# A change to a kernel

A Trainium2 kernel in Tile. Each change is traced through the code before it is run; then its result is given, and at the end why.

## The inputs

From the reference program:

~~~python
kernel_name = 'mk_seq_preln_d2_jaxref_r8_3889a9'
~~~

The reference program's inputs, by name, type and shape:

~~~text
L0_attn_x: float32 [4, 512, 256]
L0_attn_w_project: float32 [768, 256]
L0_attn_w_out: float32 [256, 256]
L0_ffn_router_w: float32 [2048, 256]
L0_ffn_router_b: float32 [2048]
L0_ffn_expert_w: float32 [8, 256, 256]
L0_ffn_expert_b: float32 [8, 256]
L1_attn_w_qkv: float32 [3072, 256]
L1_attn_w_proj: float32 [256, 2048]
L1_ffn_gate_W_packed: int32 [2048, 128]
L1_ffn_gate_scales: float32 [2048, 8]
L1_ffn_up_W_packed: int32 [2048, 128]
L1_ffn_up_scales: float32 [2048, 8]
L1_ffn_down_W_packed: int32 [256, 1024]
L1_ffn_down_scales: float32 [256, 64]
~~~

## The kernel

This version passes the check below. Parts that the changes do not touch are left out, as marked.

~~~python
from contextlib import ExitStack
import concourse.bass as bass
import concourse.tile as tile
from concourse import mybir
from concourse._compat import with_exitstack
from concourse.masks import make_identity
F32 = mybir.dt.float32
BF16 = mybir.dt.bfloat16
I32 = mybir.dt.int32
AF = mybir.ActivationFunctionType
ALU = mybir.AluOpType
AX = mybir.AxisListType
PSUM = bass.MemoryType.PSUM
P = 128
HID = 256
NS, NB = 4, 512
NT = 16
NC = 4
NBLK = 4
EPS = 1e-5
NEG = -1.0e30
NH0 = 16
NE = 8
NKV, HPK = 4, 4
SCALE1 = 1.0 / (128.0**0.5)
NJ = 8
# ... lines 27 to 45 left out
):
    nc = tc.nc
    const = ctx.enter_context(tc.tile_pool(name="const", bufs=1))
    xres = const.tile([P, NT, HID], F32, name="xres")
    def load_x(j):
        nc.sync.dma_start(
            out=xres[:, 4 * j : 4 * j + 4, :], in_=x[:, 4 * j : 4 * j + 4, :]
        )
    for t, eng in ((0, nc.sync), (2, nc.scalar)):
        eng.dma_start(out=xres[:, t : t + 2, :], in_=x[:, t : t + 2, :])
    in_order = ctx.enter_context(ExitStack())
    order = {mybir.EngineType.PE, mybir.EngineType.DVE, mybir.EngineType.Pool}
    in_order.enter_context(tc.manual_schedule(engines=order))
    ident = const.tile([P, P], F32, name="ident")
    make_identity(nc, ident)
    eps_t = const.tile([P, 1], F32, name="eps_t")
    nc.vector.memset(eps_t, EPS)
    half_t = const.tile([P, 1], F32, name="half_t")
    nc.vector.memset(half_t, 0.5)
    minus_12 = const.tile([P, 1], F32, name="minus_12")
    nc.vector.memset(minus_12, -12.0)
    last_16 = const.tile([P, 1], F32, name="last_16")
    nc.vector.tensor_scalar(last_16, ident[:, P - 1 : P], 16.0, None, ALU.mult)
    mask32 = const.tile([P, 32], F32, name="mask32")
    nc.vector.tensor_reduce(
        mask32, ident.rearrange("p (t b) -> p b t", b=32), AX.X, ALU.add
    )
    fold8 = const.tile([P, 8], F32, name="fold8")
    nc.vector.tensor_reduce(
        fold8, ident.rearrange("p (t b) -> p b t", b=8), AX.X, ALU.add
    )
    mask8 = const.tile([P, NS, 8], F32, name="mask8")
    nc.vector.tensor_copy(mask8, fold8.unsqueeze(1).to_broadcast([P, NS, 8]))
    dn = ctx.enter_context(ExitStack())
    ps_dn = dn.enter_context(tc.tile_pool(name="dn", bufs=2, space=PSUM))
    w_ffn0 = ctx.enter_context(ExitStack())
    wa = w_ffn0.enter_context(tc.tile_pool(name="w_ffn0", bufs=1, side="right"))
    rw = wa.tile([P, 2, NE, HID], F32, name="rw")
    ew = wa.tile([P, 2, NE, HID], F32, name="ew")
    b1 = w_ffn0.enter_context(tc.tile_pool(name="f0_1", bufs=1, side="right"))
    b2 = w_ffn0.enter_context(tc.tile_pool(name="f0_2", bufs=2, side="right"))
    slot = 0
    def need(engine, cost, gap=0, cond=None):
        return engine, cost, gap, cond
    class Stream:
        def __init__(self, gen, first=None):
            self.gen, self.last = gen, slot
            self.next = first or next(gen, None)
        def ready(self, left):
            if self.next is None:
                return False
            engine, cost, gap, cond = self.next
            return left[engine] > 0 and slot >= self.last + gap and (cond is None or cond())
        def go(self):
            engine, cost = self.next[:2]
            self.last = slot
            self.next = next(self.gen, None)
            return engine, cost
    streams = []
    left = {"PE": 0.0, "DVE": 0.0}
    def fill(**budget):
        nonlocal slot
        slot += 1
        for engine, b in budget.items():
            left[engine] = min(left[engine], 0.0) + b
        again = True
        while again:
            again = False
            for stream in list(streams):
                while stream.ready(left):
                    engine, cost = stream.go()
                    left[engine] -= cost
                    again = True
                if stream.next is None:
                    streams.remove(stream)
    def rsqrt_guess(out, var, pool, n):
        v = pool.tile([P, 4], F32, tag="rs_v", name=f"rs_v{n}")
        i = pool.tile([P, 4], I32, tag="rs_i", name=f"rs_i{n}")
        nc.vector.tensor_scalar(v, var, EPS, None, ALU.add)
        nc.vector.tensor_scalar(i, v.bitcast(I32), 1, None, ALU.logical_shift_right)
        nc.vector.tensor_scalar(
            out.bitcast(I32), i, -1.0, float(0x5F3759DF), ALU.mult, ALU.add
        )
        return v
    def rsqrt_steps(eng, out, v, pool, n):
        u = pool.tile([P, 4], F32, tag="rs_u", name=f"rs_u{n}")
        w = pool.tile([P, 4], F32, tag="rs_w", name=f"rs_w{n}")
        eng.tensor_tensor(u, out, out, ALU.mult)
        eng.tensor_tensor(u, u, v, ALU.mult)
        eng.tensor_scalar(w, u, 0.375, -1.25, ALU.mult, ALU.add)
        eng.tensor_tensor(w, w, u, ALU.mult)
        eng.tensor_scalar(w, w, 1.875, None, ALU.add)
        eng.tensor_tensor(out, out, w, ALU.mult)
        eng.tensor_tensor(u, out, out, ALU.mult)
        eng.tensor_tensor(u, u, v, ALU.mult)
        eng.tensor_scalar(u, u, -0.5, 1.5, ALU.mult, ALU.add)
        eng.tensor_tensor(out, out, u, ALU.mult)
    normed = []
    def norm_pieces(j, pool, small, out, deinterleave=False, eng=None, cond=None):
        yield need("DVE", 1.0, cond=lambda: not normed and (cond is None or cond()))
        normed.append(j)
        st = small.tile([P, 4, 6], F32, tag="ln_st", name=f"ln_st{j}")
        mv = small.tile([P, 4, 2], F32, tag="ln_mv", name=f"ln_mv{j}")
        rs = small.tile([P, 4], F32, tag="ln_rs", name=f"ln_rs{j}")
        for t in range(4):
            if t == 2:
                yield need("DVE", 1.0)
            nc.vector.bn_stats(st[:, t, :], xres[:, 4 * j + t, :])
            nc.vector.bn_aggr(mv[:, t, :], st[:, t, :])
        eng = eng or nc.gpsimd
        yield need("DVE", 0.6 if eng is nc.gpsimd else 2.6)
        v = rsqrt_guess(rs, mv[:, :, 1], small, j)
        rsqrt_steps(eng, rs, v, small, j)
        xn = pool.tile([P, 4, HID], F32, tag="xn", name=f"xn{j}")
        for t in range(4):
            if t % 2 == 0:
                yield need("DVE", 0.9, 2 if not t and eng is nc.gpsimd else 0)
            src, dst = xres[:, 4 * j + t, :], xn[:, t, :]
            if deinterleave:
                src = src.rearrange("p (k two) -> p two k", two=2)
                dst = dst.rearrange("p (two k) -> p two k", two=2)
            nc.vector.tensor_scalar(
                dst, src, mv[:, t, 0:1], rs[:, t : t + 1], ALU.subtract, ALU.mult
            )
        out.append(xn)
    def layernorm(j, pool, small, deinterleave=False):
        out = []
        for _ in norm_pieces(j, pool, small, out, deinterleave, nc.vector):
            pass
        normed.clear()
        return out[0]
    def transposed(xn, hc, ps_pool, tag, name):
        ps = ps_pool.tile([P, 4, P], F32, tag=tag, name=name)
        for t in range(4):
            nc.tensor.transpose(ps[:, t, :], xn[:, t, hc * P : (hc + 1) * P], ident)
        return ps
    def normed_T(j, pool, small, ps_pool, tag, deinterleave=False, out_pool=None):
        xn = layernorm(j, pool, small, deinterleave)
        xT = (out_pool or pool).tile([P, 2, 512], F32, tag="xT", name=f"xT{j}")
        for hc in range(2):
            ps = transposed(xn, hc, ps_pool, tag, f"xT_ps{j}_{hc}")
            nc.scalar.copy(xT[:, hc, :], ps.rearrange("p t q -> p (t q)"))
        return xT
    def add_residual(g, ps):
        nc.vector.tensor_tensor(xres[:, g, :], xres[:, g, :], ps, ALU.add)
    xTs = {}
    def dense(ps, g, w, pair):
        xT = xTs[g // 4]
        for hc in range(2):
            nc.tensor.matmul(
                ps, lhsT=xT[:, hc, (g % 4) * P : (g % 4 + 1) * P],
                rhs=w[:, hc, 2 * pair : 2 * pair + 2, :].rearrange("p e o -> p (e o)"),
                start=hc == 0, stop=hc == 1,
            )
    loaded, folded = {}, set()
    def fold_pieces():
        for i, w in enumerate((rw, ew)):
            for c in range(4):
                yield need(
                    "DVE", 1.4,
                    cond=lambda i=i, c=c: slot >= max(loaded.get((i, c), slot) + 3, 8),
                )
                ps = ps_dn.tile([P, 2, HID], F32, tag="dn", name=f"fold{i}_{c}")
                nc.tensor.matmul(
                    ps.rearrange("p e o -> p (e o)"), lhsT=sel[:, 4 * i + c, :], rhs=bp,
                    start=True, stop=True,
                )
                for hc in range(2):
                    to = w[:, hc, 2 * c : 2 * c + 2]
                    nc.vector.tensor_tensor(to, to, ps, ALU.add)
                folded.add((i, c))
    logits, weights, halves = {}, {}, {}
    products_left = 8 * NT
    def hidden_pieces(b):
        out = []
        done = (4 * b - 5, 1)
        yield from norm_pieces(
            b, b1, b2, out, eng=None if b else nc.vector, cond=lambda: b < 2 or done in halves
        )
        xT = b2.tile([P, 2, 512], F32, tag="xT", name=f"xT{b}")
        for hc in range(2):
            yield need("PE", 0.5, 1 - hc)
            ps = transposed(out[0], hc, ps_dn, "dn", f"xT_ps{b}_{hc}")
            ps = ps.rearrange("p t q -> p (t q)")
            if hc:
                nc.scalar.activation(xT[:, hc, :], ps, AF.Identity, bias=last_16)
            else:
                nc.scalar.copy(xT[:, hc, :], ps)
        normed.clear()
        xTs[b] = xT
    def logit_pieces():
        nonlocal products_left
        for g in range(NT):
            for pair in range(4):
                yield need(
                    "PE", 1.85,
                    cond=lambda g=g, pair=pair, at=(g - 0.9 + 0.22 * pair if g > 1 else 0.0):
                    g // 4 in xTs and (0, pair) in folded and (g < 2 or g - 2 in weights) and made() >= at,
                )
                if not pair:
                    lg = b2.tile([P, NE, HID], F32, tag="lg", name=f"lg{g}")
                ps = ps_dn.tile([P, 512], F32, tag="dn", name=f"lg_ps{g}_{pair}")
                dense(ps, g, rw, pair)
                products_left -= 1
                nc.scalar.copy(
                    lg[:, 2 * pair : 2 * pair + 2, :].rearrange("p e o -> p (e o)"), ps
                )
            logits[g] = lg, slot
    def result_pieces():
        nonlocal products_left
        for h in range(NT):
            for pair in range(4):
                yield need(
                    "PE", 1.85,
                    cond=lambda h=h, pair=pair: (1, pair) in folded
                    and h in weights and weights[h][1] < slot
                    and (pair < 2 or (h, 0) in added) and (pair or not h or (h - 1, 1) in added)
                    and (made() >= h + 1 + 0.22 * pair or not logits),
                )
                c = weights[h][0]
                if pair % 2 == 0:
                    part = b1.tile([P, 4, HID], F32, tag="part", name=f"part{h}_{pair}")
                ps = ps_dn.tile([P, 2, HID], F32, tag="dn", name=f"eo{h}_{pair}")
                dense(ps.rearrange("p e o -> p (e o)"), h, ew, pair)
                products_left -= 1
                for i in range(2):
                    e = 2 * pair + i
                    nc.scalar.mul(part[:, e % 4], ps[:, i], c[:, e : e + 1])
                if pair % 2:
                    halves[h, pair // 2] = part, slot
    steps_made = 0
    def made():
        return steps_made / 17
    def counted(pieces):
        nonlocal steps_made
        for piece in pieces:
            yield piece
            steps_made += 1
    added = set()
    def addition_pieces():
        for g in range(NT):
            for half in range(2):
                yield need(
                    "DVE", 1.55,
                    cond=lambda k=(g, half): k in halves and halves[k][1] < slot,
                )
                part = halves[g, half][0]
                tt = nc.vector.tensor_tensor
                tt(part[:, 0:2], part[:, 0:2], part[:, 2:4], ALU.add)
                tt(part[:, 0], part[:, 0], part[:, 1], ALU.add)
                tt(xres[:, g, :], xres[:, g, :], part[:, 0], ALU.add)
                added.add((g, half))
    def weight_pieces():
        tt, stt = nc.vector.tensor_tensor, nc.vector.scalar_tensor_tensor
        for g in range(NT):
            yield need("DVE", 1.25, cond=lambda: g in logits and logits[g][1] < slot)
            d = logits[g][0]
            hi4 = b1.tile([P, 4, HID], F32, tag="hi4", name=f"hi4_{g}")
            lo4 = b1.tile([P, 4, HID], F32, tag="lo4", name=f"lo4_{g}")
            m2 = b1.tile([P, HID], F32, tag="m2", name=f"m2_{g}")
            gap = b1.tile([P, HID], F32, tag="gap", name=f"gap_{g}")
            th = b1.tile([P, HID], F32, tag="th", name=f"th_{g}")
            w1 = b1.tile([P, HID], F32, tag="w1", name=f"w1_{g}")
            c1 = b2.tile([P, NE], F32, tag="c1", name=f"c1_{g}")
            sums = b2.tile([P, NE + 1], F32, tag="sums", name=f"sums_{g}")
            tt(hi4, d[:, 0:4], d[:, 4:8], ALU.max)
            yield need("DVE", 1.25)
            tt(lo4, d[:, 0:4], d[:, 4:8], ALU.min)
            yield need("DVE", 1.4)
            lo2, hi2 = lo4[:, 0:2], lo4[:, 2:4]
            tt(lo2, lo2, lo4[:, 2:4], ALU.max)
            tt(hi2, hi4[:, 0:2], hi4[:, 2:4], ALU.max)
            yield need("DVE", 1.4)
            tt(hi4[:, 0:2], hi4[:, 0:2], hi4[:, 2:4], ALU.min)
            tt(lo2, lo2, hi4[:, 0:2], ALU.max)
            yield need("DVE", 1.7)
            tt(gap, hi2[:, 0], hi2[:, 1], ALU.min)
            tt(m2, lo2[:, 0], lo2[:, 1], ALU.max)
            tt(m2, m2, gap, ALU.max)
            tt(gap, hi2[:, 0], hi2[:, 1], ALU.max)
            tt(gap, gap, m2, ALU.subtract)
            nc.scalar.activation(th, gap, AF.Tanh, scale=0.5)
            nc.scalar.activation(w1, th, AF.Identity, bias=half_t, scale=0.5)
            for e in (0, 4):
                yield need("DVE", 1.25)
                tt(
                    d[:, e : e + 4], d[:, e : e + 4],
                    m2.unsqueeze(1).to_broadcast([P, 4, HID]), ALU.subtract,
                )
            yield need("DVE", 0.7, 1)
            owing = b2.tile([P, HID], F32, tag="owing", name=f"owing_{g}_")
            nc.vector.tensor_scalar(gap, gap, 0.0, -1.0, ALU.is_equal, ALU.mult)
            stt(owing, th, -1.0, gap, ALU.add, ALU.add)
            nc.vector.memset(sums[:, NE : NE + 1], 0.0)
            for e in range(NE):
                spare = b2.tile([P, HID], BF16, tag="spare", name=f"spare_{g}_{e}")
                nc.scalar.activation(
                    spare, owing, AF.Relu, scale=-1.0, accum_out=sums[:, e : e + 1]
                )
                yield need("DVE", 0.95)
                junk = b2.tile([P, HID], BF16, tag="junk", name=f"junk_{g}_{e}")
                stt(junk, d[:, e], 0.0, w1, ALU.is_gt, ALU.mult, accum_out=c1[:, e : e + 1])
                if e < NE - 1:
                    less = b2.tile([P, HID], F32, tag="owing", name=f"owing_{g}_{e}")
                    stt(less, d[:, e], 0.0, owing, ALU.is_equal, ALU.add)
                    owing = less
            yield need("DVE", 0.3, 1)
            tt(sums[:, :NE], sums[:, :NE], sums[:, 1:], ALU.subtract)
            stt(c1, sums[:, :NE], 0.5, c1, ALU.mult, ALU.add)
            weights[g] = c1, slot
            del logits[g]
    with ExitStack() as l0:
        w0 = l0.enter_context(tc.tile_pool(name="w_l0", bufs=1))
        a1 = l0.enter_context(tc.tile_pool(name="l0_1", bufs=1))
        a2 = l0.enter_context(tc.tile_pool(name="l0_2", bufs=2))
        a3 = l0.enter_context(tc.tile_pool(name="l0_3", bufs=3))
        ps_sc = l0.enter_context(tc.tile_pool(name="l0_sc", bufs=5, space=PSUM))
        ps_mm = l0.enter_context(tc.tile_pool(name="l0_mm", bufs=1, space=PSUM))
        wp = w0.tile([P, 2, 768], F32, name="wp")
        for hc in range(2):
            eng = nc.sync if hc else nc.scalar
            eng.dma_start(out=wp[:, hc, :], in_=w_project[hc * P : (hc + 1) * P, :])
        shift_row = mask32[:, 0:1]
        qk = w0.tile([P, 4, NBLK + 2, NS, P], F32, name="qk")
        maxes = [w0.tile([P, 4, 4, 32], F32, name=f"mx{i}") for i in range(2)]
        va = w0.tile([P, NBLK * NS * NH0 * 17 + 15], F32, name="va")
        per_block = NS * NH0 * 17
        wo = w0.tile([P, 2, HID], F32, name="wo")
        def blank(j, i):
            keys = qk[:, :, j].rearrange("p g s q -> p g (s q)")
            if i == 5:
                to = va.shape[1] if j == NBLK - 1 else (j + 1) * per_block
                nc.gpsimd.memset(va[:, j * per_block : to], 1.0)
            elif i:
                nc.gpsimd.memset(keys[32 * i - 32 : 32 * i - 31], 1.0)
            else:
                nc.gpsimd.memset(keys, 0.0)
        nc.vector.memset(va[:, :per_block], 1.0)
# ... lines 384 to 388 left out
        ident_h = w0.tile([P, P], BF16, name="ident_h")
        nc.gpsimd.tensor_copy(ident_h, ident)
        later = w0.tile([P, P], BF16, name="later")
# ... lines 392 to 396 left out
        bs = a3.tile([P, 2, 512], F32, tag="pt", name="bs")
        nc.vector.memset(bs, 0.0)
        rows = b1.tile([P, 12, P], BF16, tag="part", name="rows")
        sel = rows[:, :8]
        bp = rows[:, 8:].rearrange("p i q -> p (i q)")
        def blanks(xn):
            after = b2.tile([P, 1], F32, tag="rs_v", name="after")
            nc.gpsimd.tensor_copy(after, xn[:, 3, 0:1])
            for i in range(2):
                nc.gpsimd.memset(maxes[i], 0.0)
            nc.gpsimd.memset(qk[:, :, NBLK + 1].rearrange("p g s q -> p g (s q)"), 0.0)
            for i in range(6):
                blank(1, i)
            blank(2, 5)
        def bias_pieces():
            d = bs[0:96, 0]
            br = a3.tile([P, 512], F32, tag="pt", name="br")[0:96]
            bh = a1.tile([P, 512], BF16, tag="oq", name="bh")[0:96]
            nc.gpsimd.memset(bp, 0.0)
            nc.gpsimd.tensor_scalar(d, d, 0.0625, None, ALU.mult)
            nc.gpsimd.tensor_tensor(d, d, bs[0:96, 1], ALU.subtract)
            nc.gpsimd.tensor_copy(bh, d)
            nc.gpsimd.tensor_copy(bp[0:32], bh[0:32])
            yield
            nc.gpsimd.tensor_tensor(br, d, bh, ALU.subtract)
            nc.gpsimd.tensor_copy(bh, br)
            nc.gpsimd.tensor_copy(bp[32:64], bh[32:64])
            nc.gpsimd.tensor_tensor(br, br, bh, ALU.subtract)
            nc.gpsimd.tensor_copy(bp[64:96], br[64:96])
            yield
            for i in range(8):
                nc.gpsimd.tensor_copy(sel[:, i, :], mask32[:, i : i + 1].to_broadcast([P, P]))
        def load_pair(w, dram, n):
            e, hc = divmod(n, 2)
            tc.keep_in_program_order(
                nc.sync.dma_start(
                    out=w[:, hc, 2 * e : 2 * e + 2],
                    in_=dram[hc * P : (hc + 1) * P, 2 * e : 2 * e + 2],
                )
            )
        def project(j, xT, half, stage, i):
            at = 256 * (1 - i) + 128 * half
            ps = ps_dn.tile([P, 512], F32, tag="dn", name=f"qk_ps{j}_{half}_{i}")
            for hc in range(2):
                nc.tensor.matmul(
                    ps, lhsT=wp[:, hc, at : at + P],
                    rhs=xT[:, hc].rearrange("p s q -> p (s q)"), start=hc == 0, stop=hc == 1,
                )
            nc.scalar.copy(stage[:, i], ps)
            if i:
                to = 4 + j % 2
                for r in range(8):
                    h = 32 * (r % 4)
                    eng = nc.scalar if j == 0 and r % 2 else nc.sync
                    eng.dma_start(
                        out=qk[h + 1 : h + 17, 2 * half + r // 4, j : to + 1 : to - j].rearrange(
                            "p i s q -> p i (s q)"
                        ),
                        in_=stage[16 * r : 16 * r + 16],
                    )
        def values(j, xT, s):
            ps = ps_dn.tile([P, 2, HID], F32, tag="dn", name=f"v_ps{j}_{s}")
            for i in range(2):
                for hc in range(2):
                    nc.tensor.matmul(
                        ps[:, i], lhsT=xT[:, hc, s + i], rhs=wp[:, hc, 512:768],
                        start=hc == 0, stop=hc == 1,
                    )
            at = j * per_block
            to = va[:, at : at + per_block].rearrange("p (s h d) -> p s h d", s=NS, d=17)
            nc.scalar.copy(
                to[:, s : s + 2, :, 0:16], ps.rearrange("p s (h d) -> p s h d", d=16)
            )
        def prepare(j, out=None):
            if out is None:
                out = []
                yield from norm_pieces(j, b1, b2, out)
            if j == 1:
                xT = b2.tile([P, NE, HID], F32, tag="lg", name="xT0_1")
                xT = xT.rearrange("p e o -> p (e o)")[:, :1024].rearrange(
                    "p (h s q) -> p h s q", h=2, s=NS
                )
            else:
                xT = a1.tile([P, 2, NS, P], F32, tag="xT0", name=f"xT0_{j}")
            for hc in range(2):
                yield need("PE", 0.5, 1 - hc)
                ps = transposed(out[0], hc, ps_dn, "dn", f"x0_ps{j}_{hc}")
                nc.scalar.copy(
                    xT[:, hc].rearrange("p s (g b) -> p s g b", b=8),
                    ps.rearrange("p t q -> p (t q)").rearrange(
                        "p (g s b) -> p s g b", s=NS, b=8
                    ),
                )
            normed.clear()
            for half in range(2):
                if j or half:
                    stage = a1.tile([P, 2, 512], F32, tag="stage", name=f"stage{j}_{half}")
                else:
                    stage = b2.tile([P, NE, HID], F32, tag="lg", name="stage0")
                    stage = stage.rearrange("p e o -> p (e o)")[:, :1024].rearrange(
                        "p (i q) -> p i q", i=2
                    )
                if not half and j:
                    for s in (0, 2):
                        yield need("PE", 1.75, s == 0)
                        values(j, xT, s)
                for i in range(2):
                    yield need(
                        "PE", 1.75, cond=lambda: j < 2 or n >= 8 * j - 12 and blanked >= j - 1
                    )
                    project(j, xT, half, stage, i)
            if not j:
                for s in (0, 2):
                    yield need("PE", 1.75)
                    values(j, xT, s)
        AHEAD = 400
        batches = []
        for j in range(NBLK):
            n = (4, 2, 1, 1)[j]
            for s in range(NS):
                batches += [(j, s, range(g, g + n)) for g in range(0, 4, n)]
        NBT = len(batches)
        open_scores = {}
        def queries(j, g):
            return qk[:, g, 4 + j % 2]
        def greatest(n):
            j, s, gs = batches[n]
            nk = (j + 1) * P
            tiles = [ps_sc.tile([P, 512], F32, tag="sc", name=f"s1_{n}_{h}") for h in range(4)]
            for b, g in enumerate(gs):
                for h in range(4):
                    r = slice(32 * h, 32 * h + 32)
                    nc.tensor.matmul(
                        tiles[h][:, b * nk : (b + 1) * nk].rearrange("p (c k) -> p c k", k=P),
                        lhsT=queries(j, g)[r, s], rhs=qk[r, g, : j + 1, s, :],
                        start=b == 0, stop=False,
                    )
            open_scores[n] = tiles
        def mask(n):
            j, s, gs = batches[n]
            nk, nb = (j + 1) * P, len(gs)
            tiles = open_scores.pop(n)
            for ps in tiles:
                for b in range(nb):
                    to = b * nk + j * P
                    nc.tensor.matmul(
                        ps[:, to : to + P], lhsT=ident_h, rhs=later,
                        start=False, stop=b == nb - 1,
                    )
            for h, ps in enumerate(tiles):
                nc.vector.tensor_reduce(
                    maxes[n % 2][:, :nb, h, 0],
                    ps[:, : nb * nk].rearrange("p (b k) -> p b k", b=nb), AX.X, ALU.max,
                )
        def shift(n):
            j, s, gs = batches[n]
            ps = ps_mm.tile([P, 4, P], F32, tag="mm", name=f"mxT_{n}")
            for b in range(len(gs)):
                nc.tensor.transpose(
                    ps[:, b], maxes[n % 2][:, b].rearrange("p h d -> p (h d)"), ident
                )
            g, nb = gs[0], len(gs)
            q = qk[:, g : g + nb, 4 + j % 2, s, :]
            nc.vector.tensor_tensor(q, q, ps[:, :nb], ALU.subtract)
        powers_of = {}
        def powers(n):
            j, s, gs = batches[n]
            nk, nb = (j + 1) * P, len(gs)
            tiles = [ps_sc.tile([P, 512], F32, tag="sc", name=f"s2_{n}_{h}") for h in range(4)]
            for b, g in enumerate(gs):
                for c in range(j + 1):
                    at = b * nk + c * P
                    for h in range(4):
                        r = slice(32 * h, 32 * h + 32)
                        nc.tensor.matmul(
                            tiles[h][:, at : at + P],
                            lhsT=qk[r, g, c, s, :], rhs=queries(j, g)[r, s],
                            start=True, stop=True,
                        )
            powers_of[n] = []
            for pair in range(2):
                pt = a3.tile([P, 2, 512], F32, tag="pt", name=f"pt_{n}_{pair}")
# ... lines 579 to 591 left out
                )
                powers_of[n].append(pt)
        avs_of = {}
        def mixed(n):
            j, s, gs = batches[n]
            nb = len(gs)
            av = ps_dn.tile([P, 4, P], F32, tag="dn", name=f"av_{n}")
            for b, g in enumerate(gs):
                for c in range(j + 1):
                    for r in range(4):
                        at = c * per_block + (s * NH0 + 4 * g + r) * 17
                        of = (b * (j + 1) + c) * P
                        nc.tensor.matmul(
                            av[32 * r : 32 * r + 32, b], lhsT=va[:, at : at + 32],
                            rhs=powers_of[n][r // 2][:, r % 2, of : of + P],
                            start=b == 0 and c == 0, stop=b == nb - 1 and c == j,
                        )
            del powers_of[n]
            if gs[0] == 0:
                avs_of[j, s] = a2.tile([P, 4, P], F32, tag="avs", name=f"avs_{j}_{s}")
            nc.scalar.copy(avs_of[j, s][:, gs[0] : gs[0] + nb], av[:, :nb])
        aTs = {}
        def divided(j, s):
            later = 0 if (j, s) == (0, NS - 1) else 1
            yield need("PE", 0.5, 1)
            avs = avs_of.pop((j, s))
            ps = ps_dn.tile([P, NH0, 32], F32, tag="dn", name=f"av_T{j}_{s}")
# ... lines 619 to 622 left out
            rden = a2.tile([P, NH0], F32, tag="rden", name=f"rden_{j}_{s}")
            oq = a1.tile([P, NH0, 16], F32, tag="oq", name=f"oq_{j}_{s}")
# ... lines 625 to 628 left out
            )
            yield need("PE", 0.3, 1)
            if not s:
                aTs[j] = a1.tile([P, 2, 16, NS, 8], F32, tag="aT", name=f"aT{j}")
            ps = ps_dn.tile([P, 2, P], F32, tag="dn", name=f"oq_T{j}_{s}")
# ... lines 634 to 640 left out
            for t in (0, 2):
                yield need("PE", 1.75, 1 if not t else later)
                ps = ps_dn.tile([P, 2, HID], F32, tag="dn", name=f"o0_{j}_{t}")
                for i in range(2):
                    for k in range(2):
                        nc.tensor.matmul(
                            ps[:, i],
                            lhsT=aTs[j][:, k, 4 * (t + i) : 4 * (t + i) + 4].rearrange(
                                "p g s b -> p (g s b)"
                            ),
                            rhs=wo[:, k, :], start=k == 0, stop=k == 1,
                        )
                yield need("DVE", 0.7, later)
                both = xres[:, 4 * j + t : 4 * j + t + 2, :]
                nc.vector.tensor_tensor(both, both, ps, ALU.add)
            fold_at = streams.index(fold) if fold in streams else len(streams) - 4
            streams.insert(fold_at if j else 0, Stream(hidden_pieces(j)))
        ps = ps_mm.tile([P, 4, P], F32, tag="mm", name="idle")
        for i in range(3):
            nc.tensor.matmul(
                ps.rearrange("p b q -> p (b q)"), lhsT=ident, rhs=wp[:, 0, :512],
                start=not i, stop=i == 2,
            )
        load_x(1)
        n = blanked = 0
        def steps(gen, k):
            for _ in range(k):
                piece = next(gen, None)
            return piece
        normed_0, normed_1 = [], []
        steps(norm_pieces(0, b1, b2, normed_0, eng=nc.vector), 9)
        first, second = prepare(0, normed_0), prepare(1, normed_1)
        steps(first, 3)
        steps(norm_pieces(1, b1, b2, normed_1, eng=nc.vector), 9)
        blanks(normed_1[0])
        steps(first, 4)
        waiting = steps(second, 3)
        steps(first, 3)
        for i in range(3):
            nc.sync.dma_start(out=bs[32 * i : 32 * i + 8], in_=bias)
        nc.sync.dma_start(out=wo, in_=w_out.rearrange("(k p) o -> p k o", p=P))
        greatest(0)
        mask(0)
        fold = Stream(fold_pieces())
        streams += [
            fold, Stream(addition_pieces()), Stream(counted(weight_pieces())), Stream(result_pieces()),
            Stream(logit_pieces()),
        ]
        inputs = {1: Stream(second, waiting)}
        streams.insert(0, inputs[1])
        fill(PE=2.0, DVE=0.0)
        split = bias_pieces()
        load_x(2)
        for n in range(NBT):
            j, s, gs = batches[n]
            if n in (2, 12):
                to = 2 if n == 2 else 3
                inputs[to] = Stream(prepare(to))
                streams.insert(0, inputs[to])
            if n + 1 < NBT and batches[n + 1][0] != j:
                while inputs[j + 1].next is not None:
                    fill(PE=2.0, DVE=2.0)
            with tc.high_priority(offset=AHEAD):
                if n + 1 < NBT:
                    greatest(n + 1)
                shift(n)
                if n + 1 < NBT:
                    mask(n + 1)
            fill(PE=(4.0, 2.0, 1.8, 1.6)[j], DVE=3.3 if 4 <= n < 20 else 2.6)
            with tc.high_priority(offset=AHEAD):
                if n:
                    mixed(n - 1)
                powers(n)
            if n and batches[n - 1][2][-1] == 3:
                streams.insert(0, Stream(divided(*batches[n - 1][:2])))
            fill(PE=(4.0, 2.4, 2.2, 2.0)[j], DVE=3.3 if 4 <= n < 20 else 2.6)
            if n < 8:
                w, dram = (rw, router_w) if n < 4 else (ew, expert_w)
                load_pair(w, dram, 2 * n % 8)
                load_pair(w, dram, 2 * n % 8 + 1)
                loaded[n // 4, n % 4] = slot
            if 1 <= n < 11:
                blank(2 + (n - 1) // 5, (n - 1) % 5)
                if n == 6:
                    blank(3, 5)
                blanked = n // 5
            if n < 3:
                next(split, None)
            if n == 2:
                load_x(3)
        mixed(NBT - 1)
        last = Stream(divided(*batches[NBT - 1][:2]))
        streams.insert(0, last)
        while last.next is not None:
            fill(PE=2.0, DVE=2.6)
    def dequant_pieces(pool, once, n, packed, scales, to):
        wi = pool.tile([P, 2, HID], I32, tag="dq_w", name=f"dq_w{n}")
        sc = pool.tile([P, 2, HID], F32, tag="dq_s", name=f"dq_s{n}")
# ... lines 739 to 742 left out
        mi = once.tile([P, 2, 2, HID], I32, tag="dq_m", name=f"dq_m{n}")
        si = once.tile([P, 2, 2, HID], I32, tag="dq_i", name=f"dq_i{n}")
        a = once.tile([P, 2, 2, HID], F32, tag="dq_a", name=f"dq_a{n}")
        over = once.tile([P, 2, 2, HID], F32, tag="dq_b", name=f"dq_b{n}")
        sign = once.tile([P, 2, 2, HID], F32, tag="dq_c", name=f"dq_c{n}")
# ... lines 748 to 750 left out
        yield need("DVE", 0.9)
        ts(mi[:, :, 0], wi, 7, None, ALU.bitwise_and)
        ts(mi[:, :, 1], wi, 4, 7, ALU.logical_shift_right, ALU.bitwise_and)
        nc.scalar.activation(over, mi, AF.Relu, bias=minus_12, scale=2.0)
        yield need("DVE", 0.9)
        ts(si[:, :, 0], wi, 8, None, ALU.bitwise_and)
        ts(si[:, :, 1], wi, 4, 8, ALU.logical_shift_right, ALU.bitwise_and)
        nc.scalar.activation(sign, si, AF.Identity, bias=half_t, scale=-0.125)
        yield need("DVE", 1.25)
        stt(a, mi, 4.0, mi, ALU.max, ALU.add)
        yield need("DVE", 1.25)
        stt(a, a, -4.0, over, ALU.add, ALU.add)
        yield need("DVE", 1.25)
        tt(a, a, sign, ALU.mult)
        yield need("DVE", 1.3)
        tt(to, a, sc.unsqueeze(2).to_broadcast([P, 2, 2, HID]), ALU.mult)
    with ExitStack() as l1:
        wb = l1.enter_context(tc.tile_pool(name="w_l1", bufs=1))
        wqkv = wb.tile([P, 2, NKV, HPK + 2, P], F32, name="wqkv")
        for hc in range(2):
            nc.sync.dma_start(out=wqkv[:, hc], in_=w_qkv[hc * P : (hc + 1) * P])
        wpj = wb.tile([P, NKV * HPK, HID], F32, name="wpj")
        nc.sync.dma_start(out=wpj, in_=w_proj.rearrange("(e p) h -> p e h", p=P))
        c1 = l1.enter_context(tc.tile_pool(name="l1_1", bufs=1))
        c2 = l1.enter_context(tc.tile_pool(name="l1_2", bufs=2))
        ps_a = l1.enter_context(tc.tile_pool(name="l1_a", bufs=4, space=PSUM))
        ps_y = l1.enter_context(tc.tile_pool(name="l1_y", bufs=1, space=PSUM))
        seen = mask8.rearrange("p s b -> p (s b)").unsqueeze(1).to_broadcast([P, 16, 32])
        state = {}
        def into_T(out, to, name):
            for hc in range(2):
                yield need("PE", 0.5, 1 - hc)
                ps = transposed(out[0], hc, ps_dn, "dn", f"{name}_ps{hc}")
                nc.scalar.copy(to[:, hc, :], ps.rearrange("p t q -> p (t q)"))
            normed.clear()
        def start_pieces(j):
            out = []
            yield from norm_pieces(j, c1, c1, out, cond=lambda: (4 * j + 3, 1) in added)
            xT = c2.tile([P, 2, 512], F32, tag="xT", name=f"xT1_{j}")
            yield from into_T(out, xT, f"xT1_{j}")
            v = c2.tile([P, 4, NKV, P], F32, tag="v", name=f"v{j}")
            for t in range(4):
                yield need("PE", 1.75, 0 if t else 1)
                ps = ps_dn.tile([P, 512], F32, tag="dn", name=f"v1_ps{j}_{t}")
                for hc in range(2):
                    nc.tensor.matmul(
                        ps, lhsT=xT[:, hc, t * P : (t + 1) * P], rhs=wqkv[:, hc, :, HPK + 1, :],
                        start=hc == 0, stop=hc == 1,
                    )
                nc.scalar.copy(v[:, t].rearrange("p k d -> p (k d)"), ps)
            state[j] = xT, v, []
        def project1(p, h):
            j, kv = divmod(p, NKV)
            xT = state[j][0]
            if not h:
                qT = c1.tile([P, HPK, 512], F32, tag="qT", name=f"qT{p}")
                kT = c1.tile([P, 512], F32, tag="kT", name=f"kT1_{p}")
                state["qk"] = qT, kT
            qT, kT = state["qk"]
            ps = ps_dn.tile([P, 512], F32, tag="dn", name=f"qk1_ps{p}_{h}")
            for hc in range(2):
                nc.tensor.matmul(
                    ps, lhsT=wqkv[:, hc, kv, h, :], rhs=xT[:, hc, :],
                    start=hc == 0, stop=hc == 1,
                )
            nc.scalar.copy(kT if h == HPK else qT[:, h, :], ps)
        def score(p):
            qT, kT = state.pop("qk")
            ps = ps_dn.tile([P, 4, HPK, 32], F32, tag="dn", name=f"s1_{p}")
            for t in range(4):
                for c in range(NC):
                    at = t * P + 32 * c
                    nc.tensor.matmul(
                        ps[32 * c : 32 * c + 32, t], lhsT=kT[:, at : at + 32],
                        rhs=qT[:, :, at : at + 32], start=True, stop=True,
                    )
            state["s"] = ps
        def softmax_1(p):
            ps = state.pop("s")
            sm = c1.tile([P, 16, 32], F32, tag="sm", name=f"sm{p}")
# ... lines 831 to 834 left out
            sc = c1.tile([P, 16, 4], F32, tag="sc", name=f"sc{p}")
            nc.vector.tensor_reduce(
                sc.rearrange("p i s -> p (i s)"),
                sm.rearrange("p i (s b) -> p (i s) b", b=8), AX.X, ALU.add,
            )
            mx = c1.tile([P, 16], F32, tag="mx", name=f"mx1_{p}")
            ex = c1.tile([P, 16, 4], F32, tag="ex", name=f"ex{p}")
# ... lines 842 to 847 left out
        def softmax_2(p):
            ex, mx = state.pop("ex")
            nc.vector.tensor_reduce(mx, ex, AX.X, ALU.add)
            nc.vector.reciprocal(mx, mx)
            nc.vector.tensor_tensor(
                ex, ex, mx.unsqueeze(2).to_broadcast([P, 16, 4]), ALU.mult
            )
            full = c1.tile([P, 16, NS, 8], F32, tag="full", name=f"full{p}")
# ... lines 856 to 860 left out
            pT = c1.tile([P, 4, HPK, 32], F32, tag="pT", name=f"pT{p}")
# ... lines 862 to 865 left out
        def mix(p):
            j, kv = divmod(p, NKV)
            v, pT = state[j][1], state.pop("p")
            avs = [
                ps_a.tile([P, 4, HPK, 32], F32, tag="a", name=f"a_{p}_{c}") for c in range(NC)
# ... lines 871 to 877 left out
            oT = c2.tile([P, HPK, 512], F32, tag="oT", name=f"oT{p}")
# ... lines 879 to 882 left out
        def output(p, t):
            j, kv = divmod(p, NKV)
            ys = state[j][2]
            if not kv and t % 2 == 0:
                ys.append(ps_y.tile([P, 2, HID], F32, tag=f"y{t // 2}", name=f"o1_{j}_{t}"))
            last = kv == NKV - 1
            for h in range(HPK):
                nc.tensor.matmul(
                    ys[t // 2][:, t % 2], lhsT=state["o"][:, h, t * P : (t + 1) * P],
                    rhs=wpj[:, HPK * kv + h, :],
                    start=kv == 0 and h == 0 and t % 2 == 0,
                    stop=last and h == HPK - 1 and t % 2 == 1,
                )
        def residuals(j):
            for i in range(2):
                both = xres[:, 4 * j + 2 * i : 4 * j + 2 * i + 2, :]
                nc.vector.tensor_tensor(both, both, state[j][2][i], ALU.add)
        def first_pieces(xT):
            out = []
            yield from norm_pieces(0, c1, c1, out, deinterleave=True)
            yield from into_T(out, xT, "xT2_0")
        def weight_in_pieces(dq, dq1):
            for q in range(NJ):
                yield from dequant_pieces(
                    dq, dq1, f"gu{q}",
                    [w[:, q].rearrange("p a k -> p (a k)") for w in (gate_w, up_w)],
                    [
                        lambda b, s=s: s[b : b + 1, q * 256 : (q + 1) * 256].to_broadcast([16, 256])
                        for s in (gate_s, up_s)
                    ],
                    wgu[:, :, :, q],
                )
        NP = NBLK * NKV
        inputs = Stream(start_pieces(0))
        streams.insert(0, inputs)
        while inputs.next is not None:
            fill(PE=2.0, DVE=3.0)
        LAST = 2 * NKV
        share, freed = 0.0, False
        def between(dve=None):
            fill(PE=1.9 * share + 0.2, DVE=dve or 2.7 * share + 1.4)
        for p in range(-1, NP):
            j, kv = divmod(p, NKV)
            while p == LAST + 2 and (NT - 1, 1) not in added:
                fill(PE=2.0, DVE=3.0)
            if (NT - 1, 1) in added and not freed:
                freed = True
                w_ffn0.close()
                wc = ctx.enter_context(tc.tile_pool(name="w_ffn1", bufs=1, side="right"))
                wgu = wc.tile([P, 2, 2, NJ, 2 * P], F32, name="wgu")
                x_first = wc.tile([P, 2, 512], F32, name="x_first")
                dq = l1.enter_context(tc.tile_pool(name="l1_dq", bufs=2))
                dq1 = l1.enter_context(tc.tile_pool(name="l1_dq1", bufs=1))
                streams += [Stream(first_pieces(x_first)), Stream(weight_in_pieces(dq, dq1))]
            share = products_left / (9 * (LAST + 1 - p)) if p <= LAST else 0.0
            new = p + 1 < NP
# ... lines 939 to 970 left out
    with ExitStack() as f1:
        wd_p = f1.enter_context(tc.tile_pool(name="f1_w", bufs=1))
        d2 = f1.enter_context(tc.tile_pool(name="f1_2", bufs=2))
        d1 = f1.enter_context(tc.tile_pool(name="f1_1", bufs=1))
        d3 = f1.enter_context(tc.tile_pool(name="f1_3", bufs=3))
        ps_gu = f1.enter_context(tc.tile_pool(name="f1_gu", bufs=2, space=PSUM))
        ps_x = f1.enter_context(tc.tile_pool(name="f1_x", bufs=2, space=PSUM))
        ps_o = f1.enter_context(tc.tile_pool(name="f1_o", bufs=2, space=PSUM))
        wd = wd_p.tile([P, NJ, 2, HID], F32, name="wd")
        def inner(j):
            xT = normed_T(j, d2, d2, ps_x, "x", deinterleave=True) if j else x_first
            it = d2.tile([P, NJ, 2, 512], F32, tag="it", name=f"it{j}")
            for jj in range(NJ):
                for par in range(2):
                    n = f"{j}_{jj}_{par}"
                    gp = ps_gu.tile([P, 512], F32, tag="g", name=f"g_{n}")
                    up = ps_gu.tile([P, 512], F32, tag="u", name=f"u_{n}")
# ... lines 988 to 994 left out
                    sq = d3.tile([P, 512], F32, tag="sq", name=f"sq_{n}")
                    th = d3.tile([P, 512], F32, tag="th", name=f"th_{n}")
# ... lines 997 to 1016 left out
        def down(j, it):
            for t in range(4):
                ps = ps_o.tile([P, HID], F32, tag="o", name=f"y_{j}_{t}")
                for c in range(2 * NJ):
                    nc.tensor.matmul(
                        ps, lhsT=it[:, c // 2, c % 2, t * P : (t + 1) * P],
                        rhs=wd[:, c // 2, c % 2, :], start=c == 0, stop=c == 2 * NJ - 1,
                    )
                add_residual(4 * j + t, ps)
            nc.sync.dma_start(
                out=out[:, 4 * j : 4 * j + 4, :], in_=xres[:, 4 * j : 4 * j + 4, :]
            )
# ... lines 1029 to 1035 left out
def kernel(**inputs):
# ... lines 1037 to 1040 left out
    def inner_units(m):
        m = m.reshape(*m.shape[:-1], NJ, P, 2)
        return np.swapaxes(m, -1, -2)
# ... lines 1044 to 1071 left out
    for name, m in laid.items():
        m = np.ascontiguousarray(m)
        arrays[f"in_{name}"] = m
        args.append(
            nc.dram_tensor(
# ... lines 1077 to 1079 left out
    args.append(nc.dram_tensor("out_0", (P, NT, HID), F32, kind="ExternalOutput").ap())
# ... lines 1081 to 1086 left out
~~~

## The check

Each version is built for the chip and then run in the instruction-level simulator with its race detector on. The run must end, and the outputs must be finite and agree with the reference within bounds. A version can fail by a data race, a semaphore race, a deadlock, NaN or inf, wrong values, a read of memory that it has not written, or a refusal by the build. The simulator fills memory that was never written with NaN and refuses most reads of bytes that still belong to an earlier tile. Tile gives a tile its slot at its first write; tiles of one tag take their slots in the order in which the code first writes them, while other ready work may be reordered; a deadlock over slots is found when the kernel is built.

## Change 1, to the kernel above

~~~diff
--- before.py
+++ after.py
@@ -88,9 +88,9 @@
     def need(engine, cost, gap=0, cond=None):
         return engine, cost, gap, cond
     class Stream:
-        def __init__(self, gen, first=None):
+        def __init__(self, gen):
             self.gen, self.last = gen, slot
-            self.next = first or next(gen, None)
+            self.next = next(gen, None)
         def ready(self, left):
             if self.next is None:
                 return False
@@ -298,7 +298,11 @@
     def weight_pieces():
         tt, stt = nc.vector.tensor_tensor, nc.vector.scalar_tensor_tensor
         for g in range(NT):
-            yield need("DVE", 1.25, cond=lambda: g in logits and logits[g][1] < slot)
+            yield need(
+                "DVE", 1.25,
+                cond=lambda: g in logits and logits[g][1] < slot
+                and (g < 2 or (g - 2, 1) in halves),
+            )
             d = logits[g][0]
             hi4 = b1.tile([P, 4, HID], F32, tag="hi4", name=f"hi4_{g}")
             lo4 = b1.tile([P, 4, HID], F32, tag="lo4", name=f"lo4_{g}")
@@ -488,6 +492,13 @@
                     ),
                 )
             normed.clear()
+            if j:
+                at = streams.index(addition) if j == 3 else len(streams)
+                streams.insert(at, Stream(projections(j, xT)))
+            else:
+                yield from projections(j, xT)
+        prepared = set()
+        def projections(j, xT):
             for half in range(2):
                 if j or half:
                     stage = a1.tile([P, 2, 512], F32, tag="stage", name=f"stage{j}_{half}")
@@ -498,17 +509,18 @@
                     )
                 if not half and j:
                     for s in (0, 2):
-                        yield need("PE", 1.75, s == 0)
+                        yield need("PE", 1.75, 3 if j == 3 else s == 0)
                         values(j, xT, s)
                 for i in range(2):
                     yield need(
-                        "PE", 1.75, cond=lambda: j < 2 or n >= 8 * j - 12 and blanked >= j - 1
+                        "PE", 1.75, 3 if j == 3 else 0, cond=lambda: j < 2 or n >= 8 * j - 12 and blanked >= j - 1
                     )
                     project(j, xT, half, stage, i)
             if not j:
                 for s in (0, 2):
                     yield need("PE", 1.75)
                     values(j, xT, s)
+            prepared.add(j)
         AHEAD = 400
         batches = []
         for j in range(NBLK):
@@ -653,8 +665,8 @@
                 yield need("DVE", 0.7, later)
                 both = xres[:, 4 * j + t : 4 * j + t + 2, :]
                 nc.vector.tensor_tensor(both, both, ps, ALU.add)
-            fold_at = streams.index(fold) if fold in streams else len(streams) - 4
-            streams.insert(fold_at if j else 0, Stream(hidden_pieces(j)))
+            at = streams.index(fold if fold in streams else addition)
+            streams.insert(at if j else 0, Stream(hidden_pieces(j)))
         ps = ps_mm.tile([P, 4, P], F32, tag="mm", name="idle")
         for i in range(3):
             nc.tensor.matmul(
@@ -674,7 +686,7 @@
         steps(norm_pieces(1, b1, b2, normed_1, eng=nc.vector), 9)
         blanks(normed_1[0])
         steps(first, 4)
-        waiting = steps(second, 3)
+        steps(second, 3)
         steps(first, 3)
         for i in range(3):
             nc.sync.dma_start(out=bs[32 * i : 32 * i + 8], in_=bias)
@@ -682,12 +694,11 @@
         greatest(0)
         mask(0)
         fold = Stream(fold_pieces())
-        streams += [
-            fold, Stream(addition_pieces()), Stream(counted(weight_pieces())), Stream(result_pieces()),
-            Stream(logit_pieces()),
+        addition = Stream(addition_pieces())
+        streams[:0] = [
+            fold, addition, Stream(counted(weight_pieces())), Stream(logit_pieces()),
+            Stream(result_pieces()),
         ]
-        inputs = {1: Stream(second, waiting)}
-        streams.insert(0, inputs[1])
         fill(PE=2.0, DVE=0.0)
         split = bias_pieces()
         load_x(2)
@@ -695,10 +706,9 @@
             j, s, gs = batches[n]
             if n in (2, 12):
                 to = 2 if n == 2 else 3
-                inputs[to] = Stream(prepare(to))
-                streams.insert(0, inputs[to])
+                streams.insert(0, Stream(prepare(to)))
             if n + 1 < NBT and batches[n + 1][0] != j:
-                while inputs[j + 1].next is not None:
+                while j + 1 not in prepared:
                     fill(PE=2.0, DVE=2.0)
             with tc.high_priority(offset=AHEAD):
                 if n + 1 < NBT:
~~~

### Trace

1. Hunks in order.
   - `Stream` loses its `first` argument.
   - `weight_pieces` adds `(g < 2 or (g - 2, 1) in halves)` to the first piece of each g. It concerns tags `c1` and `sums` (b2, two slots).
   - `prepare` ends after its transposes. Its second half becomes `projections(j, xT)`: own stream for j > 0, inline for j = 0. It touches tags `stage`, `xT0`, `lg`, `dn`, and the `qk` and `va` blocks.
   - The pieces of j = 3 get gap 3. A set `prepared` is filled at the end of `projections`.
   - `divided` places `hidden_pieces` by `streams.index(...)`.
   - `steps(second, 3)` discards its result.
   - The stream list is put in front by `streams[:0]`, with logits ahead of results and `addition` named. `inputs[1]` goes away.
   - The batch loop waits on `prepared`.

2. Does `steps(second, 3)` lose a piece? With `normed_1` given, the first `next` stops at hc = 0. The second emits hc 0 and stops at hc 1. The third emits hc 1, clears `normed`, and builds `Stream(projections(1, xT))`, whose constructor runs to the first `values` yield and keeps it in `self.next`. The generator then ends, so None is returned and nothing is lost. `streams` is `[]`, so `at` is 0. `addition` does not exist yet, but `if j == 3` keeps it from being read, and `projections` and `prepared` are bound by then.

3. Block 0: `steps(first, 3)` reaches the first project yield, `steps(first, 4)` emits four `project` calls, and the last `steps(first, 3)` emits both `values` and `prepared.add(0)`. The order of writes on `stage0` is as before.

4. Is block 1 ready before n = 3 asks for it? Its stream now sits last. Slot 1 has PE 2.0: two pieces at 1.75, leaving -1.5. At n = 0 the budgets are 4.0 twice: 2.5 pays two pieces, leaving -1.0, and 3.0 pays the last two. Fold is charged to the DVE budget only and waits for slot 8; logits need `xTs`. All six pieces are out in n = 0, so `prepared` holds 1. The question ends there. It also frees `xT0_1` in tag `lg` long before `lg1` needs that slot, and stage 1 tiles are fully written before any stage 2 tile.

5. Block 2. `prepare(2)` enters at n = 2, and its projections go to the end of the list, behind logits and results. Can the `while j + 1 not in prepared` at n = 11 spin forever? The project condition needs `n >= 4` and `blanked >= 1`; `blanked` is 1 after n = 5 and 2 after n = 10. Streams ahead of it hold finitely many pieces, and each `fill` adds PE 2.0 over at most a small debt, so once they run dry or block, this one advances. The prior norm is gated by `not normed`, and a holder of `normed` only has ungated pieces left until its `normed.clear()`. The loop terminates.

6. Data order for block 2: `project` writes qk blocks 2 and 4. Block 4 held block 0's queries, last used by `powers(3)`, emitted at n = 3, before `n >= 4`. Block 2's memsets `blank(2, 0..4)` are emitted at n = 1..5, which `blanked >= 1` covers. `greatest(12)` at n = 11 follows `prepared`. Tile's dependencies then order these accesses.

7. Block 3: `prepare(3)` enters at n = 12, after 2 is prepared, so every reader of `xT0_2` is already emitted when `xT0_3` takes the single `xT0` slot. Insertion uses `streams.index(addition)`; addition cannot be finished, since it needs g = 15. Six pieces at gap 3 take about 18 slots, some nine batches; if short, the loop at n = 27 raises `slot` until done. The condition is n >= 12 and blanked >= 2, both true. Block 5's previous queries end with `powers(11)`. Between two pieces the `dn` tile is copied out by ScalarE, so the gap holds no PSUM slot hostage.

8. Inserting while `fill` iterates: it walks `list(streams)`, the new stream is seen on the next round because `again` is True, and the ended `prepare` is removed by identity. `hidden_pieces` lands before fold or addition, both looked up by object, so an extra stream at the tail would not shift it.

9. Logits before results: can a slot cycle form? `lg{g}` waits for `g - 2 in weights`. `c1_g` takes the slot of `c1_{g-2}`, whose last readers are the `nc.scalar.mul` calls of result g-2, pair 3. DVE runs in program order, so emitting the write of `c1_g` first would jam it: the additions behind it would be needed to free `part`. The new condition `(g - 2, 1) in halves` puts those reads earlier. `sums` is read within its own g.

10. Does that condition livelock with `made()`? Each g has 17 yields: 5, 2, 1, 8, 1. With weights stopped before g, `made()` is g. Result g-2, pair 3 needs g - 1 + 0.66, which is below g. Logit g, pair 3 needs g - 0.24, also below g. For g = 2: result 0 needs 1.66 against 2. For g = 15: result 13 needs 14.66 against 15. At the end, results 14 and 15 need at most 16.66; `made()` reaches 16 and `not logits` releases them.

11. `part`: pair 0 needs `(h - 1, 1) in added`, pair 2 needs `(h, 0) in added`, both unchanged. `rows` shares that tag, so could `part0_0` come before fold (1, 3)? `loaded[1, 3]` is set at n = 7, slot 17, so the fold is allowed at slot 20, and fold stands ahead of addition and weights for DVE. Result 0 needs 17 weight steps, about 20 units of DVE at 3.3 a slot, starting only after `hidden_pieces(0)` (inserted around slot 14) and four logit pieces: about slot 28. Order holds with margin.

12. `hidden_pieces(2)` waits for `(3, 1) in halves`, by which time every reader of `xT0` is emitted: logits 0..3 precede weights 3, which precede result 3. Block 3 waits for (7, 1) in the same way. The reorder cannot overtake this.

13. Removed names: `waiting` has no printed use left, and `inputs` is assigned again as a Stream before its use in l1. Parts of `divided` and lines 939 to 970 are left out; they are not guessed at.

14. No new operand, shape or tile size appears; values are computed by the same instructions. The riskiest new access is the write of `c1_g` over `c1_{g-2}` now that logits lead, closed by `and (g < 2 or (g - 2, 1) in halves)`. Next is the late block 2 projection, closed by `while j + 1 not in prepared`. The forecast is a pass, with the residual risk in a slot deadlock of the reordered streams.

Verdict before the run: it passes the check (chance of passing: 86 in 100).

### Result

The version passed the check. It also gave the right result on a Trainium2 chip.

## Why change 1 passed

A near version deadlocked:

~~~text
DeadlockException: Deadlock detected!
Tile dq_wgu2_7363 (needed by I-7365, InstDMACopy from kernel.py::745) is waiting for a slot of tag 'dq_w' of pool 'l1_dq' (bufs=2); all of that tag's slots are held by dq_wgu0_7094, dq_wgu1_7281.
Tile dq_sgu2_7364 (needed by I-7366, InstDMACopy from kernel.py::747) is waiting for a slot of tag 'dq_s' of pool 'l1_dq' (bufs=2); all of that tag's slots are held by dq_sgu0_7095, dq_sgu1_7282.
Tile c1_11_5375 (needed by I-5487, InstTensorScalarPtr from kernel.py::347) is waiting for a slot of tag 'c1' of pool 'f0_2' (bufs=2); all of that tag's slots are held by c1_10_5104, c1_9_4900.
[cut]
~~~

From that version to this one:

~~~diff
--- before.py
+++ after.py
@@ -299,5 +299,9 @@
         tt, stt = nc.vector.tensor_tensor, nc.vector.scalar_tensor_tensor
         for g in range(NT):
-            yield need("DVE", 1.25, cond=lambda: g in logits and logits[g][1] < slot)
+            yield need(
+                "DVE", 1.25,
+                cond=lambda: g in logits and logits[g][1] < slot
+                and (g < 2 or (g - 2, 1) in halves),
+            )
             d = logits[g][0]
             hi4 = b1.tile([P, 4, HID], F32, tag="hi4", name=f"hi4_{g}")
@@ -490,5 +494,6 @@
             normed.clear()
             if j:
-                streams.append(Stream(projections(j, xT)))
+                at = streams.index(addition) if j == 3 else len(streams)
+                streams.insert(at, Stream(projections(j, xT)))
             else:
                 yield from projections(j, xT)
@@ -505,9 +510,9 @@
                 if not half and j:
                     for s in (0, 2):
-                        yield need("PE", 1.75, s == 0)
+                        yield need("PE", 1.75, 3 if j == 3 else s == 0)
                         values(j, xT, s)
                 for i in range(2):
                     yield need(
-                        "PE", 1.75, cond=lambda: j < 2 or n >= 8 * j - 12 and blanked >= j - 1
+                        "PE", 1.75, 3 if j == 3 else 0, cond=lambda: j < 2 or n >= 8 * j - 12 and blanked >= j - 1
                     )
                     project(j, xT, half, stage, i)
~~~

The risk is the two-slot tag `c1`. Only `nc.scalar.mul(part[:, e % 4], ps[:, i], c[:, e : e + 1])` frees `c1_{g-2}`, and `part` has one slot, freed by DVE additions. DVE is listed in `tc.manual_schedule(engines=order)`. If the write of `c1_g` is emitted before those multiplies, and they wait for additions emitted later, DVE stops for good. This rule comes from the code and Tile's slot handling.

The near version ran with `logits[g][1] < slot` alone. Its message names it: `c1_11_5375`, needed by I-5487, an `InstTensorScalarPtr` (the `stt` with `accum_out=c1[:, e : e + 1]`), with `c1_10` and `c1_9` holding both slots. So weights 11 ran ahead of result 9; that the rest of result 9 stood behind DVE additions is likely, since the message is cut. The waiting `dq_w` and `dq_s` tiles are likely a consequence.

The added `(g < 2 or (g - 2, 1) in halves)` closes it: `halves[h, pair // 2]` gets key 1 only after the pair 3 multiplies, so every reader of `c1_{g-2}` is emitted first. Before change 1 the condition was absent, but `result_pieces` stood ahead of `logit_pieces` in the list, which likely kept results close behind.

The trace in hindsight. The forecast was right. Step 9 decided it: it named the `c1` slot cycle, whose `c1` wait the near version's message shows (the printed part does not show `part`), and step 10 rightly found the new condition free of livelock (result g-2 pair 3 needs g - 0.34 against g).

One figure is loose. Step 11, "about 20 units of DVE": the printed costs of one g are 7.0 + 2.5 + 0.7 + 7.6 + 0.3 = 18.1. The gap to slot 20 survives.

Step 11's "about slot 28" is an estimate that passes through `divided`, partly left out; the result is consistent with fold before `part0_0`. The pass also settles steps 5 and 7 for this build: both `prepared` waits end. Dropping the new condition from the final version alone is not run.

To carry over. When a change reorders streams that emit work for an in-order engine, check for each small-slot tag that every reader of the tile being replaced is emitted before the write that takes its slot, and that the gate added for this cannot itself wait on what it gates.
